# A change to a kernel

A Trainium2 kernel in raw Bass for eight cores. Each change is traced through the code before it is run; then its result is given, and at the end why.

## The inputs

From the reference program:

~~~python
kernel_name = 'mk_seq_preln_d1_jaxref_2048_523892'
def setup_inputs(seed: int = 0):
    np.random.seed(seed)
    _w = jnp.asarray
    def _L0_attn_setup():
        import jax, jax.numpy as jnp
        import numpy as np
        DIM = 2048
        N_HEAD = 16
        HEAD_DIM = DIM // N_HEAD
        key = jax.random.key(seed)
        k1, k2, k3 = jax.random.split(key, 3)
        B, N = (8, 4096)
        x = jax.random.normal(k1, (B, N, DIM), dtype=jnp.float32)
        w_qkv = jax.random.normal(k2, (3 * DIM, DIM), dtype=jnp.float32) * DIM ** (-0.5)
        w_proj = jax.random.normal(k3, (DIM, DIM), dtype=jnp.float32) * DIM ** (-0.5)
        return {'x': x, 'w_qkv': w_qkv, 'w_proj': w_proj}
    _L0_attn_in = _L0_attn_setup()
    def _L0_ffn_setup():
        import jax, jax.numpy as jnp
        import numpy as np
        LHS_BITS = 8
        RHS_BITS = 8
        def fake_quant(x, bits, axes):
            qmax = 2.0 ** (bits - 1) - 1.0
            amax = jnp.max(jnp.abs(x), axis=axes, keepdims=True)
            scale = jnp.where(amax > 0, amax / qmax, jnp.ones_like(amax))
            q = jnp.clip(jnp.round(x / scale), -qmax, qmax) * scale
            return x + jax.lax.stop_gradient(q - x)
        key = jax.random.key(seed)
        k1, k2, k3 = jax.random.split(key, 3)
        B, S, D, F = (4, 2048, 2048, 2048)
        x = jax.random.normal(k1, (B, S, D), dtype=jnp.float32)
        kernel = jax.random.normal(k2, (D, F), dtype=jnp.float32) * (1.0 / np.sqrt(D))
        bias = jax.random.normal(k3, (F,), dtype=jnp.float32) * 0.02
        return {'x': x, 'kernel': kernel, 'bias': bias}
    _L0_ffn_in = _L0_ffn_setup()
    _d = {
        "L0_attn_x": _L0_attn_in["x"],
        "L0_attn_w_qkv": _L0_attn_in["w_qkv"],
        "L0_attn_w_proj": _L0_attn_in["w_proj"],
        "L0_ffn_kernel": _L0_ffn_in["kernel"],
        "L0_ffn_bias": _L0_ffn_in["bias"],
    }
    _x0 = _d["L0_attn_x"]
    _d["L0_attn_x"] = jax.random.normal(jax.random.fold_in(jax.random.key(seed), 1), (1, 8192, 2048), dtype=_x0.dtype)
    del _x0
    return _d
~~~

## The kernel

This version passes the check below. Parts that the changes do not touch are left out, as marked.

~~~python
import numpy as np
import ml_dtypes
import concourse.bass as bass
import concourse.mybir as mybir
from concourse.bass_utils import run_bass_kernel_spmd
BF = ml_dtypes.bfloat16
F32 = mybir.dt.float32
BF16 = mybir.dt.bfloat16
F16 = mybir.dt.float16
I16 = mybir.dt.int16
I8 = mybir.dt.int8
AF = mybir.ActivationFunctionType
ALU = mybir.AluOpType
AX = mybir.AxisListType
NL, D, H, HD, E = 1024, 2048, 16, 128, 6144
NT, NC, NE, NG = 8, 16, 48, 32
SCALE = float(HD) ** -0.5
EPS = 1e-5
GUARD = 1e-30
Q = 1.0 / 127.0
MAGIC = 12582912.0
NW, NX = 6, 4
HEADE, SE0, NP = 4, 6, 18
TAILE = NE - SE0 - 2 * NP
VT = 6
JOBS = ([(e, 0) for e in range(HEADE)] + [(e, 1) for e in range(HEADE)]
# ... lines 27 to 29 left out
NJ = len(JOBS)
JIDX = {jb: j for j, jb in enumerate(JOBS)}
NH = 2 * SE0
NQ = NJ - TAILE
P0 = TAILE
Y0 = P0 + 32
NS = Y0 + 32
YORD = ([(k, u) for u in range(4) for k in range(2)]
        + [(k, u) for k in range(2, NT) for u in range(4)])
YIDX = {ku: y for y, ku in enumerate(YORD)}
L0, LP = P0 + 5, 6
LASTF = ((0, 2), (2, 3), (3, 4))
LASTC = ((1536, 1792), (1792, 2048), (0, 512), (512, 1024), (1024, 1536))
SLOTB = (0, 1, 5)
def _qbank(j):
    if j >= NQ:
        return SLOTB[(j - NQ) % 3]
    if j >= NH:
        return (j - NH) % 3
    return {8: 5, 9: 1, 10: 3, 11: 2}.get(j, j % 5)
QBANK = [_qbank(j) for j in range(NJ)]
QPREV = [max([i for i in range(j) if QBANK[i] == QBANK[j]], default=None)
         for j in range(NJ)]
def wslot(e):
    if e < NW:
        return e
    if e < NW + NX:
        return e
    return (e - NW - NX) % NW
def wcount(e):
    return 16 * (1 + sum(wslot(i) == wslot(e) for i in range(e)))
PSTEPS = [(0, 0), (5, 1), (9, 2), (15, 3), (19, 4)]
PANEL = {(29 * i + a) // 4: (i, k) for i in range(NC // 2) for a, k in PSTEPS}
SETS = ((0, 1, 2), (4, 3, 5))
ORDER = (1, 5, 6, 2, 7, 3, 4)
def prod(p, m):
    return 7 * p + ORDER.index(m) + 1
def build_program():
    nc = bass.Bass("TRN2", target_bir_lowering=False,
                   dynamic_dma_scratch_size=8192)
    d_xatt = nc.dram_tensor("x_att", [NL, D], F32, kind="ExternalInput").ap()
    d_xres = nc.dram_tensor("x_res", [NL, D], F32, kind="ExternalInput").ap()
    d_wqkv = nc.dram_tensor("wqkv", [128 * NE, D], F32, kind="ExternalInput").ap()
    d_wp = nc.dram_tensor("wp", [512, 8192], F32, kind="ExternalInput").ap()
    d_wk = nc.dram_tensor("wk", [D, D], F32, kind="ExternalInput").ap()
    d_bias = nc.dram_tensor("bias", [1, D], F32, kind="ExternalInput").ap()
    d_ident = nc.dram_tensor("ident", [128, 128], F16, kind="ExternalInput").ap()
    d_idb = nc.dram_tensor("idb", [128, 128], BF16, kind="ExternalInput").ap()
    d_neg = nc.dram_tensor("neg", [128, 128], BF16, kind="ExternalInput").ap()
    d_out = nc.dram_tensor("out", [NL, D], F32, kind="ExternalOutput").ap()
    d_kq = nc.dram_tensor("kq_spill", [512, 8192], I8).ap()
    d_ks = nc.dram_tensor("ks_spill", [1, D], F32).ap()
    d_bq = nc.dram_tensor("bq_spill", [1, D], F32).ap()
    BASE = 8448
    def A(name, shape, dt, offset):
        return nc.alloc_sbuf_tensor_at(name, shape, dt, offset=BASE + offset)
# ... lines 86 to 106 left out
    idb = A("idb", [128, 128], BF16, offset=210944)
    neg = A("neg", [128, 128], BF16, offset=211200)
    cols = A("cols", [128, 312], F32, offset=211456)
    xbuf = [A(f"xbuf{t}", [128, 2048], F32,
              offset=(131072 + 8192 * t) if t < 6 else (65536 + 8192 * (t - 6)))
            for t in range(NT)]
    abuf = [A(f"abuf{i}", [128, 2048], F16, offset=81920 + 4096 * i)
            for i in range(4)]
    wkf = [A(f"wkf{i}", [128, 2048], F32, offset=163840 + 8192 * i)
           for i in range(2)]
    kqr = [A(f"kqr{i}", [128, 2048], I8, offset=212704 + 2048 * i)
           for i in range(2)]
    bw = A("bw", [32, 256], F32, offset=65536)
    kM = A("kM", [128, 256], F32, offset=204800)
    kMT = A("kMT", [128, 256], F32, offset=205824)
    kE = A("kE", [128, 512], F32, offset=204800)
    kRow = A("kRow", [128, 512], F32, offset=206848)
    kSm = A("kSm", [128, 64], F32, offset=211200)
    hst = A("hst", [128, 256], F32, offset=204800)
    sT = qT
    xqT = A("xqT", [128, 16384], BF16, offset=32768)
    yI = A("yI", [128, 16384], I16, offset=32768)
    xr = A("xr", [128, 16384], F32, offset=65536)
    kq = [A(f"kq{u}", [128, 8192], BF16,
            offset=16384 if u == 0 else 131072 + 16384 * (u - 1))
          for u in range(4)]
    V8 = [A(f"V8{i}", [128, 2048], BF16, offset=4096 * i) for i in range(2)]
# ... lines 134 to 139 left out
    def cc(i, n=1):
        return cols[:, i:i + n]
    C_BN = [0, 24]
    C_BN2 = [48, 72]
    C_MV = [96 + 2 * t for t in range(8)]
    C_RS = [112 + t for t in range(8)]
    C_NB = [120 + t for t in range(8)]
    C_KA, C_KS, C_KR = 128, 129, 130
    C_NM = [164, 168]
    C_DEN = [180, 184]
    C_RD = [188, 192]
    C_MV2 = [196 + 2 * t for t in range(8)]
    C_NMU = [212 + t for t in range(8)]
    C_RS2 = [220 + t for t in range(8)]
    C_AM = [228 + t for t in range(8)]
    C_SC = [287 + t for t in range(8)]
    C_RR = [244 + t for t in range(8)]
    C_SX = [252 + t for t in range(8)]
    C_YM = [260, 262]
    C_SY = [268 + t for t in range(8)]
    C_RY = [276 + t for t in range(8)]
    C_EPS = 284
    C_NHALF = 285
    pF = [nc.alloc_psum_tensor(f"pF{i}", [128, 512], F32) for i in range(6)]
    pH = [nc.alloc_psum_tensor(f"pH{i}", [128, 1024], F16) for i in range(2)]
# ... lines 165 to 168 left out
    def S_(name):
        if name not in sems:
            sems[name] = nc.semaphore(name).__enter__()
            cnt[name] = 0
        return sems[name]
    def inc(instr, name, k=1):
        h = S_(name)
        instr.then_inc(h, k)
        cnt[name] += k
        return (name, cnt[name])
    def wt(eng, handle):
        eng.wait_ge(S_(handle[0]), handle[1])
    def xr_half(b, h):
        c0 = 8192 * h + 1024 * b
        return xr[:, c0:c0 + 1024]
    def xr_quarter(b, u):
        c0 = 8192 * (u // 2) + 1024 * b + 512 * (u % 2)
        return xr[:, c0:c0 + 512]
    def xr_cols(b, c0, c1):
        o = 8192 * (c0 // 1024) + 1024 * b + c0 % 1024
        return xr[:, o:o + c1 - c0]
    def xr_tile(b):
        return xr.rearrange("p (h b c) -> p b h c", h=2, b=8)[:, b, :, :]
    def y_int(k):
        return yI[:, 2048 * k:2048 * (k + 1)]
    def halves(tile):
        return tile.rearrange("p (h c) -> p h c", h=2)
    def qkv_dst(e, h):
        T = (qT, kT, vT)[e // 16]
        return T.rearrange("p (x i t) -> p i x t", x=512, i=16, t=2)[
            :, e % 16, 256 * h:256 * h + 256, :]
    def qkv_src(j):
        return pF[QBANK[j]][:, :].rearrange("p (x t) -> p x t", x=256, t=2)
    def at_dst(t, hb):
        n0 = 128 * (t % 4)
        return aT.rearrange("p (h c n) -> p h c n", h=2, c=NC)[
            :, t // 4, 8 * hb:8 * hb + 8, n0:n0 + 128]
    def piece_dst(t, i):
        n0 = 128 * (t % 4) + 32 * i
        return aT.rearrange("p (h c n) -> p h c n", h=2, c=NC)[:, 1, :, n0:n0 + 32]
    def piece_cols(t):
        c0 = 96 + 32 * (t - VT)
        m2 = hst[:, c0:c0 + 8].rearrange("p (i k) -> p i k", i=4)
        return c0, m2, hst[:, c0 + 8:c0 + 12], hst[:, c0 + 12:c0 + 16]
    def pair_cols(p):
        return SE0 + 2 * p, SE0 + 2 * p + 1
    def pair_scale(p):
        return SCALE if SE0 + 2 * p < 16 else 1.0
    def bank_src(i):
        return pF[i][:, :].rearrange("p (x t) -> p x t", x=256, t=2)
    def part_src(p):
        return part[p % 2].rearrange("p (x t) -> p x t", x=256, t=2)
    def w_half(p, i, h):
        return wqb[wslot(pair_cols(p)[i])][:, 1024 * h:1024 * (h + 1)]
    def wait_pair_loaded(eng, p):
        for e in pair_cols(p):
            eng.wait_ge(S_(f"wL{wslot(e)}"), wcount(e))
    def wait_job_evac(eng, j):
        if j % 2 == 0:
            eng.wait_ge(S_("qEvV"), j // 2 + 1)
        else:
            eng.wait_ge(S_("qEvS"), j // 2 + 1)
    with nc.Block() as blk:
        @blk.sync
        def _(sync):
            for t in range(NT):
                inc(sync.dma_start(xbuf[t][:, :],
                                   d_xatt[128 * t:128 * (t + 1), :]),
                    f"xL{t}", 16)
                if t == 0:
                    inc(sync.dma_start(ident[:, :], d_ident[:, :]), "cL", 16)
            sync.wait_ge(S_("qMM"), 8)
            inc(sync.dma_start(idb[:, :], d_idb[:, :]), "cI", 16)
            inc(sync.dma_start(wkf[0][:, :], d_wk[0:128, :]), "kL0", 16)
            inc(sync.dma_start(wkf[1][:, :], d_wk[128:256, :]), "kL1", 16)
            inc(sync.dma_start(bw[:, 0:64],
                               d_bias.rearrange("o (p c) -> (o p) c", p=32)),
                "bL", 16)
            for ft in range(NC):
                if ft == 3:
                    sync.wait_ge(S_("bQ"), 1)
                    inc(sync.dma_start(
                        d_bq.rearrange("o (p c) -> (o p) c", p=32), bw[:, 0:64]),
                        "bSt", 16)
                sync.wait_ge(S_("kQ"), ft + 1)
                if ft == NC - 2:
                    inc(sync.dma_start(neg[:, :], d_neg[:, :]), "cN", 16)
                if ft + 2 < NC:
                    inc(sync.dma_start(
                        wkf[ft % 2][:, :],
                        d_wk[128 * (ft + 2):128 * (ft + 3), :]),
                        f"kL{ft % 2}", 16)
                u, f4 = ft // 4, ft % 4
                inc(sync.dma_start(
                    d_kq[128 * u:128 * (u + 1), 2048 * f4:2048 * (f4 + 1)],
                    kqr[ft % 2][:, :]), f"kSp{ft % 2}", 16)
                if ft % 2 == 1:
                    inc(sync.dma_start(d_ks[:, 128 * (ft - 1):128 * (ft + 1)],
                                       kRow[0:1, 0:256]), "kRs", 16)
            def out_store(k):
                sync.wait_ge(S_("yR"), k + 1)
                if k == NT - 2:
                    sync.wait_ge(S_("yRg"), 1)
                inc(sync.dma_start(
                    d_out[128 * k:128 * (k + 1), :].rearrange(
                        "p (h c) -> p h c", h=2), xr_tile(k)), "oS", 16)
            sync.wait_ge(S_("tO"), NG)
            sync.wait_ge(S_("bSt"), 16)
            inc(sync.dma_start(bqb[:, :], d_bq.partition_broadcast(128)),
                "bqL", 16)
            sync.wait_ge(S_("kRs"), 8 * NC)
            inc(sync.dma_start(ksb[:, :], d_ks.partition_broadcast(128)),
                "ksL", 16)
            for k in range(NT - 1):
                out_store(k)
            k = NT - 1
            for i, (c0, c1) in enumerate(LASTC):
                sync.wait_ge(S_("yRq"), i + 1)
                inc(sync.dma_start(
                    d_out[128 * k:128 * (k + 1), c0:c1],
                    xr_cols(k, c0, c1)), "oS", 16)
            sync.wait_ge(S_("oS"), 16 * (NT + 4))
        @blk.gpsimd
        def _(g):
            def wq_load(e):
                inc(g.dma_start(wqb[wslot(e)][:, :],
                                d_wqkv[128 * e:128 * (e + 1), :]),
                    f"wL{wslot(e)}", 16)
            def wp_load(u, i):
                inc(g.dma_start(wpq[u][:, 2048 * i:2048 * (i + 1)],
                                d_wp[128 * u:128 * (u + 1),
                                     2048 * i:2048 * (i + 1)]),
                    f"wpL{u}", 16)
            def rstd(t):
                g.wait_ge(S_("aVar"), t + 1)
                h = inc(g.tensor_tensor(cc(C_RS[t]), cc(C_MV[t] + 1), cc(C_NHALF),
                                        ALU.pow), "aRs")
                if t < 4:
                    wt(g, h)
                    g.wait_ge(S_("aMu"), t + 1)
                    inc(g.tensor_tensor(cc(C_NB[t]), cc(C_NB[t]), cc(C_RS[t]),
                                        ALU.mult), "aRs")
            def rstd4(t):
                g.wait_ge(S_("aVar"), t + 1)
                _, m2, rs, nb = piece_cols(t)
                h = inc(g.tensor_tensor(rs, m2[:, :, 1],
                                        cc(C_NHALF).broadcast_to([128, 4]),
                                        ALU.pow), "aRs4")
                wt(g, h)
                inc(g.tensor_tensor(nb, m2[:, :, 0], rs, ALU.mult), "aRs4")
            def kq_load(u):
                if u == 0:
                    g.wait_ge(S_("kSp0"), 128)
                    g.wait_ge(S_("kSp1"), 128)
                    g.wait_ge(S_("qMM"), NJ)
                else:
                    g.wait_ge(S_("pMM"), 28 + u)
                inc(g.dma_start(kq[u][:, :], d_kq[128 * u:128 * (u + 1), :],
                                max_dma_last_dim=2048), f"kqL{u}", 16)
            g.wait_ge(S_("vNh"), 1)
            rstd(0)
            for e in range(NW):
                if e < 5:
                    g.wait_ge(S_(f"xL{e + 1}"), 16)
                wq_load(e)
                if e < 5:
# ... lines 335 to 340 left out
            for e in range(2):
                g.wait_ge(S_("qMM"), JIDX[(e, 1)] + 1)
                wq_load(e + NW + NX)
            for e in range(2, NW):
                g.wait_ge(S_("qMM"), JIDX[(e, 1)] + 1)
                wq_load(e + NW + NX)
            for p in range(2, NP):
                e = NW + NX + NW + 2 * (p - 2)
                if e < NE:
                    g.wait_ge(S_("sMM"), prod(p, 4))
                    wq_load(e)
                    wq_load(e + 1)
            g.wait_ge(S_("sMM"), prod(NP - 1, 5))
            wp_load(0, 0)
            wp_load(0, 1)
            g.wait_ge(S_("sMM"), prod(NP - 1, 6))
            wp_load(0, 2)
            wp_load(0, 3)
            g.wait_ge(S_("sMM"), prod(NP - 1, 4))
            for i in range(4):
                wp_load(1, i)
            g.wait_ge(S_("kQ"), NC - 1)
            wp_load(2, 0)
            wp_load(2, 1)
            g.wait_ge(S_("kQ"), NC)
            wp_load(2, 2)
            wp_load(2, 3)
            def norm(n):
                g.wait_ge(S_("vRc"), n + 1)
                e3 = Ebuf[n % 2].rearrange("p (j n) -> p j n", j=4)
                rb = cc(C_RD[n % 2], 4).unsqueeze(2).broadcast_to([128, 4, 128])
                inc(g.tensor_tensor(e3, e3, rb, ALU.mult), "gNm")
            for n in range(NG):
                norm(n)
                if n < 4:
                    g.wait_ge(S_("qMM"), JIDX[(NE - TAILE + n, 1)] + 1)
                    wp_load(3, n)
                if n == 16:
                    kq_load(0)
# ... lines 380 to 396 left out
        def _(s):
            def norm(t):
                s.wait_ge(S_("aRs"), 2 * t + 2)
                inc(s.activation(abuf[t % 4][:, :], xbuf[t][:, :], AF.Identity,
                                 bias=cc(C_NB[t]), scale=cc(C_RS[t])), "aN")
            def norm4(t):
                s.wait_ge(S_("aRs4"), 2 * (t - VT) + 2)
                s.wait_ge(S_("aT"), 2 * (t - 3))
                _, _, rs, nb = piece_cols(t)
                for i in range(4):
                    cs = slice(512 * i, 512 * (i + 1))
                    inc(s.activation(abuf[t % 4][:, cs], xbuf[t][:, cs], AF.Identity,
                                     bias=nb[:, i:i + 1], scale=rs[:, i:i + 1]), "aN4")
            def at_evac(t):
                s.wait_ge(S_("aT"), 2 * t + 2)
                src = pH[1][:, :].rearrange("p (c n) -> p c n", c=8)
                inc(s.copy(at_dst(t, 1), src), "aEvS")
            def q_evac(j):
                e, h = JOBS[j]
                s.wait_ge(S_("qMM"), j + 1)
                if e < 16:
                    inc(s.activation(qkv_dst(e, h), qkv_src(j), AF.Copy,
                                     scale=SCALE), "qEvS" if j % 2 else "qEvV")
                else:
                    inc(s.copy(qkv_dst(e, h), qkv_src(j)), "qEvS")
            def u_seed(p):
                b1, b2, _ = SETS[p % 2]
                s.wait_ge(S_("sMM"), prod(p, 1))
                if p >= 2:
                    s.wait_ge(S_("sC12"), p - 1)
                else:
                    wait_job_evac(s, (9, 10)[p])
                inc(s.copy(pF[b2][:, :], pF[b1][:, :]), "sU1")
            def m5_part(p):
                s.wait_ge(S_("sMM"), prod(p, 5))
                inc(s.activation(part[p % 2][:, :], pB[p % 2], AF.Copy,
                                 scale=pair_scale(p)), "sP5")
            def u2_seed(p):
                _, b2, b3 = SETS[p % 2]
                s.wait_ge(S_("sMM"), prod(p, 6))
                if p < 2:
                    wait_job_evac(s, (11, 8)[p])
                inc(s.copy(pF[b3][:, :], pF[b2][:, :]), "sU2")
            def c11(p):
                e1, _ = pair_cols(p)
                if e1 == 16:
                    s.wait_ge(S_("bSt"), 16)
                s.wait_ge(S_("sMM"), prod(p, 2))
                inc(s.activation(qkv_dst(e1, 0), bank_src(SETS[p % 2][0]), AF.Copy,
                                 scale=pair_scale(p)), "sC11")
            def u3_part(p):
                s.wait_ge(S_("sMM"), prod(p, 7))
                if p >= 1:
                    s.wait_ge(S_("sC22"), p)
                inc(s.activation(part2[:, :], pF[SETS[p % 2][2]][:, :], AF.Copy,
                                 scale=pair_scale(p)), "sU3")
            def c21(p):
                _, e2 = pair_cols(p)
                s.wait_ge(S_("sMM"), prod(p, 4))
                inc(s.activation(qkv_dst(e2, 0), bank_src(SETS[p % 2][2]), AF.Copy,
                                 scale=pair_scale(p)), "sC21")
            def exps(g):
                s.wait_ge(S_("vMx"), g + 1)
                if g >= 2:
                    s.wait_ge(S_("vTr"), g - 1)
                for j in range(4):
                    cs = slice(128 * j, 128 * (j + 1))
                    i = s.activation(Ebuf[g % 2][:, cs], pF[3 + g % 2][:, cs],
                                     AF.Exp, bias=cc(C_NM[g % 2] + j),
                                     accum_out=cc(C_DEN[g % 2] + j))
                inc(i, "sEx")
            def mask(g):
                if g == 0:
                    s.wait_ge(S_("cN"), 16)
                    s.wait_ge(S_("sC12"), NP)
                if g >= 2:
                    s.wait_ge(S_("sEx"), g - 1)
                inc(s.copy(pF[3 + g % 2].rearrange("p (j n) -> p j n", j=4),
                           neg[:, :].unsqueeze(1).broadcast_to([128, 4, 128])), "sMk")
            def xres_load(b):
                s.wait_ge(S_("tS"), 4 * b + 4)
                s.wait_ge(S_("vP"), 2 * b + 2)
                inc(s.dma_start(
                    xr_tile(b), d_xres[128 * b:128 * (b + 1), :].rearrange(
                        "p (h c) -> p h c", h=2)), f"xrL{b}", 16)
            def st_evac(g):
                s.wait_ge(S_("tO"), g + 1)
                inc(s.copy(sT[:, 512 * g:512 * (g + 1)], pF[2][:, :]), "sSt")
            def lt_evac(n):
                s.wait_ge(S_("lT"), n + 1)
                inc(s.copy(xqT[:, 1024 * n:1024 * (n + 1)], pL), "lE")
            def l_center(b, h):
                cs = slice(1024 * h, 1024 * (h + 1))
                if h == 0:
                    s.wait_ge(S_("lMu"), b + 1)
                    if b >= 1:
                        s.wait_ge(S_("lQ"), 2 * b)
                inc(s.activation(zb[:, cs], xr_half(b, h), AF.Identity,
                                 bias=cc(C_NMU[b])), "lC")
            def l_rstd(b):
                h = inc(s.activation(cc(C_RS2[b]), cc(C_MV2[b] + 1), AF.Ln,
                                     bias=cc(C_EPS)), "sS")
                wt(s, h)
                inc(s.activation(cc(C_RS2[b]), cc(C_RS2[b]), AF.Exp,
                                 scale=-0.5), "lRs")
            def l_round(b, h):
                cs = slice(1024 * h, 1024 * (h + 1))
                if h == 0:
                    s.wait_ge(S_("lR"), b + 1)
                inc(s.activation(zb[:, cs], zb[:, cs], AF.Copy,
                                 bias=MAGIC, scale=cc(C_RR[b])), "lZ")
            def y_round(k):
                s.wait_ge(S_("yS"), k + 1)
                inc(s.activation(y_int(k), tt[k % 3][:, :], AF.Relu,
                                 scale=cc(C_RY[k])), "yZ")
# ... lines 512 to 574 left out
        def _(v):
# ... lines 576 to 590 left out
            def norm(t):
                v.wait_ge(S_("aRs"), t + 5)
                v.wait_ge(S_("aT"), 2 * (t - 3))
                inc(v.tensor_scalar(abuf[t % 4][:, :], xbuf[t][:, :], cc(C_MV[t]),
                                    cc(C_RS[t]), ALU.subtract, ALU.mult), "aN")
# ... lines 596 to 625 left out
            def x_transp(t):
                for i in range(4):
                    v.wait_ge(S_("aN4"), 4 * (t - VT) + i + 1)
                    inc(v.transpose(piece_dst(t, i),
                                    abuf[t % 4][:, 512 * i:512 * (i + 1)]), "aTd")
            def at_evac(t, both=False):
                v.wait_ge(S_("aT"), 2 * t + 1)
                src = pH[0][:, :].rearrange("p (c n) -> p c n", c=8)
                inc(v.tensor_copy(at_dst(t, 0), src), "aEvV")
                if both:
                    v.wait_ge(S_("aT"), 2 * t + 2)
                    src = pH[1][:, :].rearrange("p (c n) -> p c n", c=8)
                    inc(v.tensor_copy(at_dst(t, 1), src), "aEvS")
            def q_evac(j):
                e, h = JOBS[j]
                v.wait_ge(S_("qMM"), j + 1)
                if e < 16:
                    inc(v.tensor_scalar(qkv_dst(e, h), qkv_src(j), SCALE, None,
                                        ALU.mult), "qEvV")
                else:
                    inc(v.tensor_copy(qkv_dst(e, h), qkv_src(j)), "qEvV")
            def scale_of(amax, sc, rc, name):
                h = inc(v.tensor_scalar(sc, amax, Q, GUARD, ALU.mult, ALU.max),
                        "vS")
                wt(v, h)
                return inc(v.reciprocal(rc, sc), name)
            def bias_quant():
                hz = inc(v.memset(bw[:, 64:256], 0.0), "vS")
                v.wait_ge(S_("bL"), 16)
                wt(v, hz)
                h = inc(v.reduce_max(bw[:, 64:65], bw[:, 0:64], AX.X,
                                     apply_absolute_value=True), "vS")
                wt(v, h)
                h = inc(v.transpose(bw[:, 96:128], bw[:, 64:96]), "vS")
                wt(v, h)
                h = inc(v.reduce_max(bw[0:1, 192:193], bw[0:1, 96:128], AX.X), "vS")
                wt(v, h)
                h = scale_of(bw[0:1, 192:193], bw[0:1, 193:194], bw[0:1, 194:195],
                             "vS")
                wt(v, h)
                h0 = inc(v.tensor_copy(bw[0:1, 128:160],
                                       bw[0:1, 194:195].broadcast_to([1, 32])), "vS")
                h1 = inc(v.tensor_copy(bw[0:1, 160:192],
                                       bw[0:1, 193:194].broadcast_to([1, 32])), "vS")
                wt(v, h0)
                wt(v, h1)
                h = inc(v.transpose(bw[:, 64:128], bw[:, 128:192]), "vS")
                wt(v, h)
                h = inc(v.tensor_scalar(bw[:, 0:64], bw[:, 0:64], bw[:, 64:65], MAGIC,
                                        ALU.mult, ALU.add), "vS")
                wt(v, h)
                inc(v.tensor_scalar(bw[:, 0:64], bw[:, 0:64], MAGIC, bw[:, 96:97],
                                    ALU.subtract, ALU.mult), "bQ")
            def k_max(ft):
                v.wait_ge(S_(f"kL{ft % 2}"), 16 * (ft // 2 + 1))
                c0 = 128 * (ft % 2)
                w3 = wkf[ft % 2].rearrange("p (c n) -> p n c", c=NC)
                return inc(v.reduce_max(kM[:, c0:c0 + 128], w3, AX.X,
                                        apply_absolute_value=True), "vS")
            def k_scale(i, h0, h1):
                wt(v, h0)
                wt(v, h1)
                h = inc(v.transpose(kMT[:, :], kM[:, :]), "vS")
                wt(v, h)
                h = inc(v.tensor_reduce(
                    kSm[:, 0:8], kMT.rearrange("p (j n) -> p j n", j=8), AX.X,
                    ALU.max), "vS")
                wt(v, h)
                for q in range(1, 4):
                    h = inc(v.tensor_copy(kSm[0:32, 8 * q:8 * q + 8],
                                          kSm[32 * q:32 * q + 32, 0:8]), "vS")
                wt(v, h)
                h = inc(v.tensor_reduce(
                    kSm[0:32, 32:40],
                    kSm[0:32, 0:32].rearrange("p (q j) -> p j q", q=4), AX.X,
                    ALU.max), "vS")
                wt(v, h)
                h = inc(v.tensor_scalar(kSm[0:32, 40:48], kSm[0:32, 32:40], Q,
                                        GUARD, ALU.mult, ALU.max), "vS")
                wt(v, h)
                h = inc(v.reciprocal(kSm[0:32, 48:56], kSm[0:32, 40:48]), "vS")
                wt(v, h)
                for q in range(1, 4):
                    h = inc(v.tensor_copy(kSm[32 * q:32 * q + 32, 40:56],
                                          kSm[0:32, 40:56]), "vS")
                wt(v, h)
                h = inc(v.tensor_copy(
                    kE.rearrange("p (j n) -> p j n", j=16),
                    kSm[:, 40:56].unsqueeze(2).broadcast_to([128, 16, 32])),
                    "vS")
                wt(v, h)
                if i >= 1:
                    v.wait_ge(S_("kRs"), 16 * i)
                return inc(v.transpose(kRow[:, :], kE[:, :]), "vS")
            def k_quant(ft, h):
                wt(v, h)
                if ft >= 2:
                    v.wait_ge(S_(f"kSp{ft % 2}"), 16 * (ft // 2))
                c0 = 256 + 128 * (ft % 2)
                rb = kRow[:, c0:c0 + 128].unsqueeze(1).broadcast_to([128, NC, 128])
                inc(v.tensor_tensor(kqr[ft % 2].rearrange("p (c n) -> p c n", c=NC),
                                    wkf[ft % 2].rearrange("p (c n) -> p c n", c=NC),
                                    rb, ALU.mult), "kQ")
            kh = {}
            def panel(spot):
                if spot not in PANEL:
                    return
                i, k = PANEL[spot]
                if k < 2:
                    kh[k] = k_max(2 * i + k)
                elif k == 2:
                    kh[2] = k_scale(i, kh[0], kh[1])
                else:
                    k_quant(2 * i + k - 3, kh[2])
            def x_sum(m):
                a11, a21, a12, a22 = (aT[:, 4096 * i:4096 * (i + 1)]
                                      for i in range(4))
                if m == 2:
                    v.wait_ge(S_("vSx"), 1)
                elif m == 4:
                    v.wait_ge(S_("vSx"), 2)
                elif m == 3:
                    v.wait_ge(S_("qMM"), NH)
                    v.wait_ge(S_("vSx"), 3)
                out, i0, i1 = {
                    1: (tA[1][:, :], a12, a11),
                    2: (tA[2][:, :], a22, tA[1][:, :]),
                    4: (tA[4][:, :], a21, tA[2][:, :]),
                    3: (a12, a22, a12)}[m]
                inc(v.tensor_tensor(out, i0, i1, ALU.subtract), "vSx")
            def x_back():
                a12, a22 = (aT[:, 4096 * i:4096 * (i + 1)] for i in (2, 3))
                v.wait_ge(S_("sMM"), prod(NP - 1, 7))
                inc(v.tensor_tensor(a12, a22, a12, ALU.subtract), "vXb")
            def w_sum(p, m):
                a11, a12 = w_half(p, 0, 0), w_half(p, 0, 1)
                a21, a22 = w_half(p, 1, 0), w_half(p, 1, 1)
                if m == 0:
                    wait_pair_loaded(v, p)
                elif m == 1:
                    v.wait_ge(S_("wS"), 4 * p + 1)
                elif m == 3:
                    v.wait_ge(S_("wS"), 4 * p + 2)
                if p >= 1:
                    v.wait_ge(S_("sMM"), prod(p - 1, (5, 6, 7, 3)[m]))
                i0, i1, op = ((a21, a22, ALU.add),
                              (wS[0][:, :], a11, ALU.subtract),
                              (a11, a21, ALU.subtract),
                              (a12, wS[1][:, :], ALU.subtract))[m]
                inc(v.tensor_tensor(wS[m][:, :], i0, i1, op), "wS")
            def c22(p):
                e1, e2 = pair_cols(p)
                if e1 == 16:
                    v.wait_ge(S_("bSt"), 16)
                v.wait_ge(S_("sMM"), prod(p, 5))
                v.wait_ge(S_("sU3"), p + 1)
                inc(v.scalar_tensor_tensor(
                    qkv_dst(e2, 1), pB[p % 2].rearrange(
                        "p (x t) -> p x t", x=256, t=2), pair_scale(p),
                    part2.rearrange("p (x t) -> p x t", x=256, t=2),
                    ALU.mult, ALU.add), "sC22")
            def c12(p):
                e1, _ = pair_cols(p)
                v.wait_ge(S_("sMM"), prod(p, 3))
                v.wait_ge(S_("sP5"), p + 1)
                inc(v.scalar_tensor_tensor(
                    qkv_dst(e1, 1), bank_src(SETS[p % 2][1]), pair_scale(p),
                    part_src(p), ALU.mult, ALU.add), "sC12")
            def row_max(g):
                v.wait_ge(S_("tS"), g + 1)
                inc(v.tensor_reduce(
                    cc(C_NM[g % 2], 4),
                    pF[3 + g % 2].rearrange("p (j n) -> p j n", j=4), AX.X,
                    ALU.max, negate=True), "vMx")
            def a_recip(g):
                v.wait_ge(S_("sEx"), g + 1)
                if g >= 2:
                    v.wait_ge(S_("gNm"), g - 1)
                inc(v.reciprocal(cc(C_RD[g % 2], 4), cc(C_DEN[g % 2], 4)),
                    "vRc")
            def a_transp(g):
                v.wait_ge(S_("gNm"), g + 1)
                if g == 0:
                    v.wait_ge(S_("kRs"), 8 * NC)
                if g >= 2:
                    v.wait_ge(S_("tO"), g - 1)
                inc(v.transpose(aTT[g % 2][:, :], Ebuf[g % 2][:, :]), "vTr")
            def v8_evac(m):
                v.wait_ge(S_("vP"), m + 1)
                if m >= 4:
                    v.wait_ge(S_("tO"), 2 * m - 6)
                inc(v.tensor_copy(
                    V8[(m // 2) % 2][:, 1024 * (m % 2):1024 * (m % 2) + 1024],
                    pV), "vE")
            def p_evac(b, u):
                v.wait_ge(S_("pMM"), 4 * b + u + 1)
                if u == 0:
                    v.wait_ge(S_(f"xrL{b}"), 16)
                xq4 = xr_quarter(b, u)
                h = inc(v.tensor_tensor(xq4, pF[SLOTB[(P0 + 4 * b + u) % 3]][:, :], xq4,
                                        ALU.add), "pEv")
                wt(v, h)
                return inc(v.bn_stats(cc(C_BN2[b % 2] + 6 * u, 6), xq4), "vS")
            def l_mean(b, h):
                wt(v, h)
                h = inc(v.bn_aggr(cc(C_MV2[b], 2), cc(C_BN2[b % 2], 24)), "vS")
                wt(v, h)
                inc(v.tensor_scalar(cc(C_NMU[b]), cc(C_MV2[b]), -1.0, None,
                                    ALU.mult), "lMu")
            def l_max(b, h):
                cs = slice(1024 * h, 1024 * (h + 1))
                v.wait_ge(S_("lC"), 2 * b + h + 1)
                return inc(v.reduce_max(cc(C_AM[b] + 8 * h), zb[:, cs], AX.X,
                                        apply_absolute_value=True), "vS")
            def l_scale(b, h0, h1):
                wt(v, h0)
                wt(v, h1)
# ... lines 843 to 849 left out
            def l_quant(b, h):
                cs = slice(1024 * h, 1024 * (h + 1))
                v.wait_ge(S_("lZ"), 2 * b + h + 1)
                if b >= 1:
                    v.wait_ge(S_("lT"), 2 * b - 1 + h)
                inc(v.tensor_scalar(qx[:, cs], zb[:, cs], MAGIC, None,
                                    ALU.subtract), "lQ")
# ... lines 857 to 867 left out
            def y_bias(h, cs):
                wt(v, h)
                t7 = tt[(NT - 1) % 3][:, cs]
                return inc(v.tensor_tensor(t7, t7, bqb[:, cs], ALU.add), "vS")
            def y_scale(k):
                v.wait_ge(S_("yB"), YIDX[(k, 3)] + 1)
                h = inc(v.reduce_max(cc(C_YM[k % 2]), tt[k % 3][:, :], AX.X),
                        "vS")
                wt(v, h)
                scale_of(cc(C_YM[k % 2]), cc(C_SY[k]), cc(C_RY[k]), "yS")
            def y_add_half(k):
                v.wait_ge(S_("yZ"), k + 1)
                h0 = xr_half(k, 0)
                inc(v.scalar_tensor_tensor(h0, y_int(k)[:, 0:1024], cc(C_SY[k]), h0,
                                           ALU.mult, ALU.add), "yR")
            def y_add(k):
                v.wait_ge(S_("yZ"), k + 1)
                inc(v.scalar_tensor_tensor(xr_tile(k), halves(y_int(k)),
                                           cc(C_SY[k]), xr_tile(k), ALU.mult,
                                           ALU.add), "yR")
# ... lines 888 to 909 left out
            v.wait_ge(S_("qEvV"), 2)
            for j in range(4, NH, 2):
                q_evac(j)
                if j >= 6:
                    x_sum({6: 1, 8: 2, 10: 4}[j])
# ... lines 915 to 918 left out
            w_sum(0, 2)
            w_sum(0, 3)
            for p in range(NP):
                if p + 1 < NP:
                    w_sum(p + 1, 0)
                    w_sum(p + 1, 1)
                panel(3 * p)
                c22(p)
                if p + 1 < NP:
                    w_sum(p + 1, 2)
                panel(3 * p + 1)
                if p == 1:
                    bias_quant()
                elif p == NP - 1:
                    x_back()
                c12(p)
                if p + 1 < NP:
                    w_sum(p + 1, 3)
                panel(3 * p + 2)
            for j in range(NH, NQ):
                if j % 2 == 0:
                    q_evac(j)
                panel(3 * NP + j - NH)
            for sl in range(NS + 1):
                if sl < NG:
                    row_max(sl)
                if 1 <= sl <= NG:
                    a_transp(sl - 1)
                f = sl - 1
                if 0 <= f < TAILE and (NQ + f) % 2 == 0:
                    q_evac(NQ + f)
                if P0 <= f < Y0:
                    b, u = (f - P0) // 4, (f - P0) % 4
# ... lines 952 to 1027 left out
        def _(tn):
            def a_transpose(t):
                tn.wait_ge(S_("aN"), t + 1)
                for hb in range(2):
                    if t >= 1:
                        tn.wait_ge(S_("aEvV" if hb == 0 else "aEvS"), t)
                    for j in range(8):
                        c = 8 * hb + j
# ... lines 1036 to 1039 left out
            def q_part(j, c0, c1):
                e, h = JOBS[j]
                if c0 == 0:
# ... lines 1043 to 1046 left out
                    if j == NH:
                        tn.wait_ge(S_("sC11"), NP - 1)
                    elif j == NH + 1:
                        tn.wait_ge(S_("sC12"), NP - 1)
                    elif j == NH + 2:
                        tn.wait_ge(S_("sC21"), NP - 1)
                    elif j == NQ:
                        tn.wait_ge(S_("vXb"), 1)
                    elif j == NQ + 2:
                        tn.wait_ge(S_("sC21"), NP)
                for c in range(c0, c1):
                    mm = tn.matmul(pF[QBANK[j]][:, :],
# ... lines 1059 to 1132 left out
            def scores(g):
                if g == 0:
                    tn.wait_ge(S_("qEvV"), NQ // 2)
                    tn.wait_ge(S_("qEvS"), NQ // 2)
                    tn.wait_ge(S_("sC11"), NP)
                    tn.wait_ge(S_("sC21"), NP)
                if g == 16:
                    tn.wait_ge(S_("qEvV"), NJ // 2)
                    tn.wait_ge(S_("qEvS"), NJ // 2)
                    tn.wait_ge(S_("sC12"), NP)
                    tn.wait_ge(S_("sC22"), NP)
                tn.wait_ge(S_("sMk"), g + 1)
                for j in range(4):
# ... lines 1146 to 1150 left out
            def v_transpose(m):
                if m == 0:
                    tn.wait_ge(S_("cI"), 16)
                    tn.wait_ge(S_("sC22"), NP)
                else:
                    tn.wait_ge(S_("vE"), m)
# ... lines 1157 to 1161 left out
            def l_transpose(n):
                tn.wait_ge(S_("lQ"), n + 1)
                if n >= 1:
                    tn.wait_ge(S_("lE"), n)
                for j in range(8):
                    c0 = 1024 * (n % 2) + 128 * j
                    tr = tn.transpose(pL[:, 128 * j:128 * (j + 1)],
                                      qx[:, c0:c0 + 128], idb[:, :])
                inc(tr, "lT")
# ... lines 1171 to 1183 left out
            def p_part(b, u, c0, c1):
                f = P0 + 4 * b + u
                if c0 == 0:
# ... lines 1187 to 1190 left out
                    if f - 3 < P0:
                        wait_job_evac(tn, NQ + f - 3)
                    else:
                        tn.wait_ge(S_("pEv"), f - 3 - P0 + 1)
# ... lines 1195 to 1245 left out
            def warm(n):
                for i in range(n):
                    tn.matmul(pF[5][:, :], aTT[0][:, 0:128], aTT[0][:, :],
                              start=True, stop=True)
# ... lines 1250 to 1310 left out
_CACHE = {}
# ... lines 1312 to 1328 left out
    neg = m.astype(BF)
# ... lines 1330 to 1354 left out
def kernel(L0_attn_x, L0_attn_w_qkv, L0_attn_w_proj, L0_ffn_kernel, L0_ffn_bias):
    in_maps, rows_all = _host_inputs(L0_attn_x, L0_attn_w_qkv, L0_attn_w_proj,
                                     L0_ffn_kernel, L0_ffn_bias)
    if "p" not in _CACHE:
        _CACHE["p"] = build_program()
    res = run_bass_kernel_spmd(_CACHE["p"], in_maps, core_ids=list(range(8)))
    out = np.empty((1, 8192, 2048), dtype=np.float32)
    for k in range(8):
        out[0, rows_all[k]] = res.results[k]["out"]
    return out
~~~

## The check

Each version is built for the chip and then run in the instruction-level simulator with its race detector on. The run must end, and the outputs must be finite and agree with the reference within bounds. A version can fail by a data race, a semaphore race, a deadlock, NaN or inf, wrong values, a read of memory that it has not written, or a refusal by the build. The simulator fills memory that was never written with NaN and refuses most reads of bytes that still belong to an earlier tile.

## Change 1, to the kernel above

~~~diff
--- before.py
+++ after.py
@@ -58,8 +58,9 @@
     return (e - NW - NX) % NW
 def wcount(e):
     return 16 * (1 + sum(wslot(i) == wslot(e) for i in range(e)))
-PSTEPS = [(0, 0), (5, 1), (9, 2), (15, 3), (19, 4)]
-PANEL = {(29 * i + a) // 4: (i, k) for i in range(NC // 2) for a, k in PSTEPS}
+BP = 3
+KMAX = {i + (i >= BP): i for i in range(NC)}
+KQUANT = {p + 1: i for p, i in KMAX.items()}
 SETS = ((0, 1, 2), (4, 3, 5))
 ORDER = (1, 5, 6, 2, 7, 3, 4)
 def prod(p, m):
@@ -117,11 +118,13 @@
     kqr = [A(f"kqr{i}", [128, 2048], I8, offset=212704 + 2048 * i)
            for i in range(2)]
     bw = A("bw", [32, 256], F32, offset=65536)
-    kM = A("kM", [128, 256], F32, offset=204800)
-    kMT = A("kMT", [128, 256], F32, offset=205824)
-    kE = A("kE", [128, 512], F32, offset=204800)
-    kRow = A("kRow", [128, 512], F32, offset=206848)
-    kSm = A("kSm", [128, 64], F32, offset=211200)
+    kM = A("kM", [128, 128], F32, offset=204800)
+    kMT = A("kMT", [128, 128], F32, offset=205312)
+    kE = A("kE", [128, 128], F32, offset=205824)
+    kRow = [A(f"kRow{i}", [128, 128], F32, offset=206848 + 512 * i)
+            for i in range(2)]
+    kRec = A("kRec", [128, 128], F32, offset=207872)
+    kSm = A("kSm", [128, 32], F32, offset=208384)
     hst = A("hst", [128, 256], F32, offset=204800)
     sT = qT
     xqT = A("xqT", [128, 16384], BF16, offset=32768)
@@ -237,22 +240,22 @@
                     f"xL{t}", 16)
                 if t == 0:
                     inc(sync.dma_start(ident[:, :], d_ident[:, :]), "cL", 16)
+            sync.wait_ge(S_("aN"), 6)
+            inc(sync.dma_start(wkf[0][:, :], d_wk[0:128, :]), "kL0", 16)
+            inc(sync.dma_start(wkf[1][:, :], d_wk[128:256, :]), "kL1", 16)
             sync.wait_ge(S_("qMM"), 8)
             inc(sync.dma_start(idb[:, :], d_idb[:, :]), "cI", 16)
-            inc(sync.dma_start(wkf[0][:, :], d_wk[0:128, :]), "kL0", 16)
-            inc(sync.dma_start(wkf[1][:, :], d_wk[128:256, :]), "kL1", 16)
+            inc(sync.dma_start(neg[:, :], d_neg[:, :]), "cN", 16)
             inc(sync.dma_start(bw[:, 0:64],
                                d_bias.rearrange("o (p c) -> (o p) c", p=32)),
                 "bL", 16)
             for ft in range(NC):
-                if ft == 3:
+                if ft == BP:
                     sync.wait_ge(S_("bQ"), 1)
                     inc(sync.dma_start(
                         d_bq.rearrange("o (p c) -> (o p) c", p=32), bw[:, 0:64]),
                         "bSt", 16)
                 sync.wait_ge(S_("kQ"), ft + 1)
-                if ft == NC - 2:
-                    inc(sync.dma_start(neg[:, :], d_neg[:, :]), "cN", 16)
                 if ft + 2 < NC:
                     inc(sync.dma_start(
                         wkf[ft % 2][:, :],
@@ -262,9 +265,8 @@
                 inc(sync.dma_start(
                     d_kq[128 * u:128 * (u + 1), 2048 * f4:2048 * (f4 + 1)],
                     kqr[ft % 2][:, :]), f"kSp{ft % 2}", 16)
-                if ft % 2 == 1:
-                    inc(sync.dma_start(d_ks[:, 128 * (ft - 1):128 * (ft + 1)],
-                                       kRow[0:1, 0:256]), "kRs", 16)
+                inc(sync.dma_start(d_ks[:, 128 * ft:128 * (ft + 1)],
+                                   kRow[ft % 2][0:1, :]), "kRs", 16)
             def out_store(k):
                 sync.wait_ge(S_("yR"), k + 1)
                 if k == NT - 2:
@@ -276,7 +278,7 @@
             sync.wait_ge(S_("bSt"), 16)
             inc(sync.dma_start(bqb[:, :], d_bq.partition_broadcast(128)),
                 "bqL", 16)
-            sync.wait_ge(S_("kRs"), 8 * NC)
+            sync.wait_ge(S_("kRs"), 16 * NC)
             inc(sync.dma_start(ksb[:, :], d_ks.partition_broadcast(128)),
                 "ksL", 16)
             for k in range(NT - 1):
@@ -325,6 +327,26 @@
                     g.wait_ge(S_("pMM"), 28 + u)
                 inc(g.dma_start(kq[u][:, :], d_kq[128 * u:128 * (u + 1), :],
                                 max_dma_last_dim=2048), f"kqL{u}", 16)
+            def k_chain(i):
+                g.wait_ge(S_("kA"), i + 1)
+                for q in range(1, 4):
+                    h = inc(g.tensor_copy(kSm[0:32, 4 * q:4 * q + 4],
+                                          kSm[32 * q:32 * q + 32, 0:4]), "gC")
+                wt(g, h)
+                h = inc(g.tensor_tensor(kSm[0:32, 16:24], kSm[0:32, 0:8],
+                                        kSm[0:32, 8:16], ALU.max), "gC")
+                wt(g, h)
+                h = inc(g.tensor_tensor(kSm[0:32, 24:28], kSm[0:32, 16:20],
+                                        kSm[0:32, 20:24], ALU.max), "gC")
+                wt(g, h)
+                h = inc(g.tensor_scalar(kSm[0:32, 28:32], kSm[0:32, 24:28], Q,
+                                        GUARD, ALU.mult, ALU.max), "gC")
+                wt(g, h)
+                for q in range(4):
+                    c = g.tensor_copy(
+                        kE[32 * q:32 * q + 32, :].rearrange("p (j n) -> p j n", j=4),
+                        kSm[0:32, 28:32].unsqueeze(2).broadcast_to([32, 4, 32]))
+                inc(c, "kE")
             g.wait_ge(S_("vNh"), 1)
             rstd(0)
             for e in range(NW):
@@ -344,12 +366,22 @@
             for e in range(2, NW):
                 g.wait_ge(S_("qMM"), JIDX[(e, 1)] + 1)
                 wq_load(e + NW + NX)
-            for p in range(2, NP):
+            for p in range(NP):
+                if p in KMAX:
+                    k_chain(KMAX[p])
+                if p < 2:
+                    continue
                 e = NW + NX + NW + 2 * (p - 2)
                 if e < NE:
                     g.wait_ge(S_("sMM"), prod(p, 4))
                     wq_load(e)
                     wq_load(e + 1)
+            g.wait_ge(S_("kQ"), NC - 1)
+            wp_load(2, 0)
+            wp_load(2, 1)
+            g.wait_ge(S_("kQ"), NC)
+            wp_load(2, 2)
+            wp_load(2, 3)
             g.wait_ge(S_("sMM"), prod(NP - 1, 5))
             wp_load(0, 0)
             wp_load(0, 1)
@@ -359,12 +391,6 @@
             g.wait_ge(S_("sMM"), prod(NP - 1, 4))
             for i in range(4):
                 wp_load(1, i)
-            g.wait_ge(S_("kQ"), NC - 1)
-            wp_load(2, 0)
-            wp_load(2, 1)
-            g.wait_ge(S_("kQ"), NC)
-            wp_load(2, 2)
-            wp_load(2, 3)
             def norm(n):
                 g.wait_ge(S_("vRc"), n + 1)
                 e3 = Ebuf[n % 2].rearrange("p (j n) -> p j n", j=4)
@@ -678,65 +704,29 @@
                                     ALU.subtract, ALU.mult), "bQ")
             def k_max(ft):
                 v.wait_ge(S_(f"kL{ft % 2}"), 16 * (ft // 2 + 1))
-                c0 = 128 * (ft % 2)
                 w3 = wkf[ft % 2].rearrange("p (c n) -> p n c", c=NC)
-                return inc(v.reduce_max(kM[:, c0:c0 + 128], w3, AX.X,
-                                        apply_absolute_value=True), "vS")
-            def k_scale(i, h0, h1):
-                wt(v, h0)
-                wt(v, h1)
+                h = inc(v.reduce_max(kM[:, :], w3, AX.X,
+                                     apply_absolute_value=True), "vS")
+                wt(v, h)
                 h = inc(v.transpose(kMT[:, :], kM[:, :]), "vS")
                 wt(v, h)
-                h = inc(v.tensor_reduce(
-                    kSm[:, 0:8], kMT.rearrange("p (j n) -> p j n", j=8), AX.X,
-                    ALU.max), "vS")
-                wt(v, h)
-                for q in range(1, 4):
-                    h = inc(v.tensor_copy(kSm[0:32, 8 * q:8 * q + 8],
-                                          kSm[32 * q:32 * q + 32, 0:8]), "vS")
-                wt(v, h)
-                h = inc(v.tensor_reduce(
-                    kSm[0:32, 32:40],
-                    kSm[0:32, 0:32].rearrange("p (q j) -> p j q", q=4), AX.X,
-                    ALU.max), "vS")
-                wt(v, h)
-                h = inc(v.tensor_scalar(kSm[0:32, 40:48], kSm[0:32, 32:40], Q,
-                                        GUARD, ALU.mult, ALU.max), "vS")
-                wt(v, h)
-                h = inc(v.reciprocal(kSm[0:32, 48:56], kSm[0:32, 40:48]), "vS")
-                wt(v, h)
-                for q in range(1, 4):
-                    h = inc(v.tensor_copy(kSm[32 * q:32 * q + 32, 40:56],
-                                          kSm[0:32, 40:56]), "vS")
-                wt(v, h)
-                h = inc(v.tensor_copy(
-                    kE.rearrange("p (j n) -> p j n", j=16),
-                    kSm[:, 40:56].unsqueeze(2).broadcast_to([128, 16, 32])),
-                    "vS")
-                wt(v, h)
-                if i >= 1:
-                    v.wait_ge(S_("kRs"), 16 * i)
-                return inc(v.transpose(kRow[:, :], kE[:, :]), "vS")
-            def k_quant(ft, h):
+                inc(v.tensor_reduce(
+                    kSm[:, 0:4], kMT.rearrange("p (j n) -> p j n", j=4), AX.X,
+                    ALU.max), "kA")
+            def k_quant(ft):
+                v.wait_ge(S_("kE"), ft + 1)
+                if ft >= 2:
+                    v.wait_ge(S_("kRs"), 16 * (ft - 1))
+                h = inc(v.transpose(kRow[ft % 2][:, :], kE[:, :]), "vS")
+                wt(v, h)
+                h = inc(v.reciprocal(kRec[:, :], kRow[ft % 2][:, :]), "vS")
                 wt(v, h)
                 if ft >= 2:
                     v.wait_ge(S_(f"kSp{ft % 2}"), 16 * (ft // 2))
-                c0 = 256 + 128 * (ft % 2)
-                rb = kRow[:, c0:c0 + 128].unsqueeze(1).broadcast_to([128, NC, 128])
+                rb = kRec[:, :].unsqueeze(1).broadcast_to([128, NC, 128])
                 inc(v.tensor_tensor(kqr[ft % 2].rearrange("p (c n) -> p c n", c=NC),
                                     wkf[ft % 2].rearrange("p (c n) -> p c n", c=NC),
                                     rb, ALU.mult), "kQ")
-            kh = {}
-            def panel(spot):
-                if spot not in PANEL:
-                    return
-                i, k = PANEL[spot]
-                if k < 2:
-                    kh[k] = k_max(2 * i + k)
-                elif k == 2:
-                    kh[2] = k_scale(i, kh[0], kh[1])
-                else:
-                    k_quant(2 * i + k - 3, kh[2])
             def x_sum(m):
                 a11, a21, a12, a22 = (aT[:, 4096 * i:4096 * (i + 1)]
                                       for i in range(4))
@@ -806,7 +796,7 @@
             def a_transp(g):
                 v.wait_ge(S_("gNm"), g + 1)
                 if g == 0:
-                    v.wait_ge(S_("kRs"), 8 * NC)
+                    v.wait_ge(S_("kRs"), 16 * NC)
                 if g >= 2:
                     v.wait_ge(S_("tO"), g - 1)
                 inc(v.transpose(aTT[g % 2][:, :], Ebuf[g % 2][:, :]), "vTr")
@@ -922,23 +912,24 @@
                 if p + 1 < NP:
                     w_sum(p + 1, 0)
                     w_sum(p + 1, 1)
-                panel(3 * p)
+                else:
+                    k_quant(KQUANT[p])
                 c22(p)
                 if p + 1 < NP:
                     w_sum(p + 1, 2)
-                panel(3 * p + 1)
-                if p == 1:
-                    bias_quant()
-                elif p == NP - 1:
+                else:
                     x_back()
                 c12(p)
                 if p + 1 < NP:
                     w_sum(p + 1, 3)
-                panel(3 * p + 2)
-            for j in range(NH, NQ):
-                if j % 2 == 0:
-                    q_evac(j)
-                panel(3 * NP + j - NH)
+                    if p in KQUANT:
+                        k_quant(KQUANT[p])
+                if p in KMAX:
+                    k_max(KMAX[p])
+                if p == BP:
+                    bias_quant()
+            for j in range(NH, NQ, 2):
+                q_evac(j)
             for sl in range(NS + 1):
                 if sl < NG:
                     row_max(sl)
~~~

### Trace

**1. Hunks in order.**
- Constants: `PSTEPS`/`PANEL` give way to `BP = 3`, `KMAX`, `KQUANT`.
- Layout: `kM`, `kMT`, `kE` shrink; `kRow` becomes two tiles; `kRec` is new; `kSm` moves from 211200 to 208384.
- sync: the first `wkf` loads follow `aN >= 6`; `neg` is loaded after `qMM >= 8`; the bias store sits at `ft == BP`; a `kRs` store is issued every panel; the final `kRs` wait is `16 * NC`.
- gpsimd: `k_chain` is new (`kA`, `gC`, `kE`); `wp_load(2, *)` moves up.
- vector: `k_max`, `k_quant` are rewritten and called from the `p` loop; `bias_quant` moves to p = 3; the `a_transp` wait becomes `16 * NC`.

**2. Schedule.** `KMAX` is 0→0, 1→1, 2→2, 4→3, ..., 16→15. `KQUANT` is 1→0, 2→1, 3→2, 5→3, ..., 17→15. Vector at p=0 runs `k_max(0)`; p=1 runs `k_quant(0)` then `k_max(1)`; p=3 runs `k_quant(2)` then `bias_quant`; p=4 runs `k_max(3)`; p=16 runs `k_quant(14)`, `k_max(15)`; p=17 takes the else branch, `k_quant(15)`. All 16 panels run once, in order.

**3. Bytes.** `kM` 204800–205312, `kMT` to 205824, `kE` 205824–206336, `kRow[0]` 206848–207360, `kRow[1]` to 207872, `kRec` to 208384, `kSm` to 208512. All lie within the old 204800–208896 range, with no mutual overlap. The DMA-read bytes of `kRow` are the same 206848–207872 as before, still covered by the `a_transp` wait: 16 stores times 16 is 256 = `16 * NC`. `hst` (204800–205824) is overlapped as before, and is now first overwritten later, after `c12(0)`.

**4. Is `neg` at 211200 free early?** Its printed alias was the old `kSm`, now moved. The load follows `qMM >= 8`. The buffers in the left-out allocation lines cannot be checked.

**5. Do the early `wkf` loads hit `xbuf4`/`xbuf5`?** `wkf0` is at 163840, the address of `xbuf4`; `wkf1` is at 172032, that of `xbuf5`. Both printed norms increment `aN`, and `VT = 6` sends tiles 6 and 7 to `aN4`, so six is the full count. `aN >= 6` therefore covers the norms of tiles 4 and 5. Those wait on `aRs`, which follows `aVar`; the stats bodies are left out. `bw` aliases `xbuf6` and stays behind `qMM >= 8`.

**6. Arithmetic.** The 32x32 transpose and reduce give `kSm[32a+i, b]`, the maximum in quadrant a of column 32b+i. Three copies put quadrants 1–3 in columns 4:16; the two maxima, 8 then 4 columns wide, give 24:28; the scale lands in 28:32. `kE[32q+i, 32j+n]` is scale(i, j), so the transposed `kRow` row holds column 32j+n'. The reciprocal goes to `kRec`. Values match the former scheme.

**7. gpsimd hazards.** The Trainium skill says consecutive Pool instructions are no barrier between cores, so dependent steps need a semaphore wait. Each dependent step has `wt(g, h)`. The first three `kE` copies carry no increment, but each core finishes its share in order before the last copy, whose completion needs all eight cores. Operands are all in SBUF.

**8. `kSm`/`kE` reuse.** `k_max(i+1)` overwrites `kSm[:, 0:4]` after `k_quant(i)` waited `kE >= i + 1`, the end of chain i. Chain i+1 writes `kE` after `kA >= i + 2`, which follows the transpose that `k_quant(i)` waited for. Closed both ways. The same path orders `kMT`.

**9. Deadlock?** Chain at p waits for the end of vector iteration p, which needs pair p+1 (columns 8+2p, 9+2p). Those were loaded at gpsimd iteration p-2 or in the prologue. `bQ` comes at p=3, after `kQ` = 3, and sync asks for it at ft=3. `bSt` is wanted at `e1 == 16`, p=5. `wp_load(2)` waits `kQ` 15 and 16, reached at p=16 and p=17 with no later gpsimd step needed. No cycle.

**10. Moved `wp_load(2)`.** It loses its position behind three `sMM` waits. Its `kQ` conditions fit two 8192-byte halves over `wkf0`, `wkf1`; the `wpq` offsets are left out, so the alias is unsettled.

**11. `kRow` reuse against the store.** `k_quant(ft)` waits `kRs`, `16 * (ft - 1)`, before transposing into `kRow[ft % 2]`, last read by store ft-2. Which stores may be in flight then? At ft=2: sync iteration 0 issues store 0 after `kQ >= 1`; iteration 1 issues store 1 after `kQ >= 2`, raised by `k_quant(1)` at p=2. At p=3 vector waits `kRs >= 16`. Nothing makes store 1 wait for store 0 to complete, so both can be outstanding on one semaphore.

**12. Does another wait order store 0?** Sync between the two waits only `kQ`. Vector's `k_max(2)` waits `kL0`, a load issued before store 0, which says nothing of it. The `kSp0` wait comes after the transpose and concerns another DMA. The next printed wait at the full count is `16 * NC`. A middle panel repeats it: ft=8 waits 112 while stores 6 and 7 may both be open; ft=15 waits 224 with stores 13 and 14.

**13. Is queue order enough?** No: the Trainium skill states that completion is not FIFO per issuing engine, and that when two DMAs in flight share one semaphore, a wait for the first's count can be filled by the second's increments. It calls for one semaphore per slot. The former code waited `16 * i` when only i stores had been issued, and `kSp0`/`kSp1` are split by parity; the new `kRs` wait has neither property.

**14. Weighing.** Layout, arithmetic and chain order close. The wait `kRs >= 16 * (ft - 1)` can be met by either of two unordered stores, first at ft=2. The overwrite of `kRow` under a store's read is its consequence, so the ambiguous wait should be reported first. In real time store 0 is usually long done, so values would likely be right; the detector judges order, not timing. The forecast is a semaphore race, with some doubt over whether the detector takes same-queue stores as ordered.

Verdict before the run: it fails with a semaphore race (chance of passing: 23 in 100).

### Result

The version was refused by the build.

~~~text
AssertionError: tensor_tensor on nc.gpsimd: max with in0 dt.float32, in1 dt.float32 and out dt.float32 has no Pool-engine datapath: with a floating-point out the Pool engine runs only pow, or add, subtract and mult on floating-point inputs (neuron-cc: NCC_IBIR766 "the Pool engine only supports pow/add/subtract/mult for float TensorTensor", or NCC_IXCG966 / NCC_IXCG083 when in0 is a 32- or 64-bit integer); use nc.vector.tensor_tensor
  line 1350, in kernel: _CACHE["p"] = build_program()
  line 293, in build_program: @blk.gpsimd
  line 371, in _: k_chain(KMAX[p])
  line 336, in k_chain: h = inc(g.tensor_tensor(kSm[0:32, 16:24], kSm[0:32, 0:8],
~~~

## Trying a fix

The build refuses `g.tensor_tensor(kSm[0:32, 16:24], kSm[0:32, 0:8], kSm[0:32, 8:16], ALU.max)` in `k_chain`: all operands are float32, and for them Pool's `tensor_tensor` runs only pow, add, subtract and mult. Change 1 moved the quadrant maximum there. The second `ALU.max`, into `kSm[0:32, 24:28]`, has the same slip. A repair can take both maxima on Vector between Pool's gather and its broadcast. `k_fold` does so, taking the tiny scale step too, after `w_sum(p + 1, 1)`, so that Pool keeps all the copies. Steps 11 to 13 of the trace also hold: at ft=2, `kRs >= 16` can be filled by store 1 while store 0 still reads `kRow[0]`. The patch counts `kRs` by parity, 16 * (ft // 2) before reuse and 8 * NC for each at the end.

~~~diff
--- before.py
+++ after.py
@@ -267,5 +267,5 @@
                     kqr[ft % 2][:, :]), f"kSp{ft % 2}", 16)
                 inc(sync.dma_start(d_ks[:, 128 * ft:128 * (ft + 1)],
-                                   kRow[ft % 2][0:1, :]), "kRs", 16)
+                                   kRow[ft % 2][0:1, :]), f"kRs{ft % 2}", 16)
             def out_store(k):
                 sync.wait_ge(S_("yR"), k + 1)
@@ -279,5 +279,6 @@
             inc(sync.dma_start(bqb[:, :], d_bq.partition_broadcast(128)),
                 "bqL", 16)
-            sync.wait_ge(S_("kRs"), 16 * NC)
+            sync.wait_ge(S_("kRs0"), 8 * NC)
+            sync.wait_ge(S_("kRs1"), 8 * NC)
             inc(sync.dma_start(ksb[:, :], d_ks.partition_broadcast(128)),
                 "ksL", 16)
@@ -333,14 +334,5 @@
                     h = inc(g.tensor_copy(kSm[0:32, 4 * q:4 * q + 4],
                                           kSm[32 * q:32 * q + 32, 0:4]), "gC")
-                wt(g, h)
-                h = inc(g.tensor_tensor(kSm[0:32, 16:24], kSm[0:32, 0:8],
-                                        kSm[0:32, 8:16], ALU.max), "gC")
-                wt(g, h)
-                h = inc(g.tensor_tensor(kSm[0:32, 24:28], kSm[0:32, 16:20],
-                                        kSm[0:32, 20:24], ALU.max), "gC")
-                wt(g, h)
-                h = inc(g.tensor_scalar(kSm[0:32, 28:32], kSm[0:32, 24:28], Q,
-                                        GUARD, ALU.mult, ALU.max), "gC")
-                wt(g, h)
+                g.wait_ge(S_("kF"), i + 1)
                 for q in range(4):
                     c = g.tensor_copy(
@@ -714,8 +706,17 @@
                     kSm[:, 0:4], kMT.rearrange("p (j n) -> p j n", j=4), AX.X,
                     ALU.max), "kA")
+            def k_fold(ft):
+                v.wait_ge(S_("gC"), 3 * (ft + 1))
+                h = inc(v.tensor_reduce(
+                    kSm[0:32, 24:28],
+                    kSm[0:32, 0:16].rearrange("p (q j) -> p j q", q=4), AX.X,
+                    ALU.max), "vS")
+                wt(v, h)
+                inc(v.tensor_scalar(kSm[0:32, 28:32], kSm[0:32, 24:28], Q,
+                                    GUARD, ALU.mult, ALU.max), "kF")
             def k_quant(ft):
                 v.wait_ge(S_("kE"), ft + 1)
                 if ft >= 2:
-                    v.wait_ge(S_("kRs"), 16 * (ft - 1))
+                    v.wait_ge(S_(f"kRs{ft % 2}"), 16 * (ft // 2))
                 h = inc(v.transpose(kRow[ft % 2][:, :], kE[:, :]), "vS")
                 wt(v, h)
@@ -797,5 +798,6 @@
                 v.wait_ge(S_("gNm"), g + 1)
                 if g == 0:
-                    v.wait_ge(S_("kRs"), 16 * NC)
+                    v.wait_ge(S_("kRs0"), 8 * NC)
+                    v.wait_ge(S_("kRs1"), 8 * NC)
                 if g >= 2:
                     v.wait_ge(S_("tO"), g - 1)
@@ -913,5 +915,8 @@
                     w_sum(p + 1, 0)
                     w_sum(p + 1, 1)
+                    if p in KQUANT:
+                        k_fold(KQUANT[p])
                 else:
+                    k_fold(KQUANT[p])
                     k_quant(KQUANT[p])
                 c22(p)
~~~

Pool is left with copies only, and Vector supplies both maxima. The new handshake counts three `gC` increments and one `kF` per panel. Pool's chain at p now waits for Vector at p+1, past `w_sum(p + 2, 1)`; pair p+2 was loaded at p-1 or earlier, so no cycle appears. Each `kRs` parity receives eight stores, 128 in all. The remaining risks are an alias in the left-out allocations under the moved loads, and the three uncounted `kE` copies. Chance of passing: 73 in 100.

The patched version passed the check.

The pass confirms that the build accepts `k_chain` without its float max, and that the handshake over `gC` and `kF` neither races nor deadlocks. The patch cures the fault for the check; it was not run on a chip. It gives up Pool's fold and scale step, which return to Vector, and adds one handshake per panel. Moving the `tensor_scalar` and splitting `kRs` were never tested alone, so neither is shown to be needed.

## Why change 1 failed

The deciding rule comes from the message: Pool's datapath for a `tensor_tensor` depends on the operator as well as the dtype, and float max is not among its forms. Before the change one `v.tensor_reduce` on Vector, into `kSm[0:32, 32:40]`, took the maximum over the quadrants that the two Pool calls now split between them, so the rule never applied to it. For `kRs` the rule is that an increment outside a wait's count is safe only when ordered after the wait or after the counted increments; store 1's is neither at ft=2. The old `16 * i` wait came when only i stores had been issued.

On a chip. The build refuses this version, so no program exists and nothing reaches a chip.

The trace in hindsight. Step 7 went wrong. It checked ordering between Pool instructions and closed operand legality with "Operands are all in SBUF". It never set `ALU.max` on float operands against what the engine runs in a `tensor_tensor`. The printed code gave a cue but not the rule: the older gpsimd `tensor_tensor` calls shown use `ALU.pow` and `ALU.mult`, while max is new there. The rule itself comes from the message. Since the build precedes any simulation, a refusal outranks the race chosen in step 14.

Steps 11 to 13 hold by the code: at ft=2, `kRs >= 16` can be met with stores 0 and 1 both open. No run reached that wait in its unsplit form, so what the detector would have reported is not shown. The patched version no longer has it.

To carry over. When a step moves to gpsimd, check the operator and dtype of each instruction form as well as its memory: a float `tensor_tensor` on Pool runs only pow, add, subtract and mult, so a maximum in that form is refused there. Where it is taken on Vector instead, between steps that stay on Pool, it needs a wait on each side of it.
